# A change to a kernel

A Trainium2 kernel in raw Bass. Each change is traced through the code before it is run; then its result is given, and at the end why.

## The inputs

The reference program's inputs, by name, type and shape:

~~~text
x: float32 [8, 256, 1024]
ctx_4096: float32 [8, 256, 1024]
L0_xattn_Wq: float32 [1024, 1024]
L0_xattn_bq: float32 [1024]
L0_xattn_Wk: float32 [1024, 1024]
L0_xattn_bk: float32 [1024]
L0_ffn_gate_q: int32 [3584, 1024]
L0_ffn_gate_absmax: float32 [57344]
L0_ffn_up_q: int32 [3584, 1024]
L0_ffn_up_absmax: float32 [57344]
L0_ffn_down_q: int32 [1024, 3584]
L0_ffn_down_absmax: float32 [57344]
~~~

## The kernel

This version passes the check below. Parts that the changes do not touch are left out, as marked.

~~~python
from contextlib import ExitStack
import numpy as np
import concourse.bass as bass
from concourse import mybir
ALU = mybir.AluOpType
ACT = mybir.ActivationFunctionType
AX = mybir.AxisListType
F32 = mybir.dt.float32
F16 = mybir.dt.float16
BF16 = mybir.dt.bfloat16
I32 = mybir.dt.int32
P = 128
BANK = 512
BATCH, SEQ, DIM = 8, 256, 1024
HID = 3584
QBLOCK = 64
TOK = BATCH * SEQ
KT = DIM // P
NT = TOK // P
TB = SEQ // P
CH = HID // P
KB = DIM // QBLOCK
MB = HID // QBLOCK
EPS = 1e-5
SCORE_SCALE = float(DIM) ** -0.5
X_SCALE = 1024.0
W_SCALE = 1024.0
# ... lines 28 to 32 left out
P_SCALE = 1024.0
TINY = 1e-15
RSQRT_SEED = 0x5F3759DF
# ... lines 36 to 51 stand in the diff
EVENTS = 12
PERIODS = CH // 2
FIRST_UNITS = 4
UNITS = 6 * CH
LEAD = 2
NBLK = TOK // BANK
Q_RING, P_RING, T_RING = 3, 3, 2
ROW_BANK, COL_BANK = 4, 3
EARLY_UNITS = 3
def unit_of(p, e):
    u = FIRST_UNITS + EVENTS * p + e
    if e < 4:
        return u, 2 * p + 1, (e // 2, e % 2)
    if e < 6:
        return u, 2 * p, (2, e - 4)
    if e < 10:
        return u, 2 * p + 2, ((e - 6) // 2, e % 2)
    return u, 2 * p + 1, (2, e - 10)
# ... lines 70 to 77 left out
def wait(eng, sem, count):
    if not isinstance(count, int) or count > 0:
        eng.wait_ge(sem, count)
PARTS = ((0, 0), (0, 1), (1, 0))
def rsqrt(nc, out, var, guess, tmp, link):
# ... lines 83 to 85 left out
    for _ in range(NEWTON_STEPS):
# ... lines 87 to 90 left out
    yield link(nc.vector.tensor_scalar(out, out, X_SCALE, None, ALU.mult))
class Shared:
    pass
class Units:
    def __init__(self, nc, stack):
        def sb(name, shape, dt):
            return stack.enter_context(nc.sbuf_tensor(name, shape, dt))
# ... lines 98 to 110 stand in the diff
        self.s_wlo = sem("s_wlo")
def load_unit(nc, eng, un, t, u, ring, chunk, kind):
    mat, half = kind
    if mat < 2:
        src = (t.gate_q, t.up_q)[mat][bass.ds(chunk * P, P), half * BANK:(half + 1) * BANK]
        eng.dma_start(un.q[:, ring, :], src).then_inc(un.s_q[ring], 16)
    else:
# ... lines 118 to 158 stand in the diff
    dve.wait_ge(un.s_whi, u + 1)
    nc.vector.scalar_tensor_tensor(out=un.halves[:, ring, 1, :], in0=un.w[:, slot, :], scalar=1.0, in1=un.halves[:, ring, 0, :],
                                   op0=ALU.mult, op1=ALU.subtract).then_inc(un.s_wlo, 1)
def turn_unit(nc, sp, un, u, ring, dst):
    sp.wait_ge(un.s_wlo, u + 1)
    sp.dma_start(dst.rearrange("p a k m -> p (a k) m"), un.halves[:, ring, :, :].rearrange("p a c -> p (a c)"),
                 transpose=True).then_inc(un.s_turned[ring], 16)
def turned_count(u):
    return 16 * (u // T_RING + 1)
def xattn_ffn_kernel(nc, x, ctx, Wq, bq, Wk, bk, gate_q, gate_absmax, up_q, up_absmax, down_q, down_absmax, out):
    with ExitStack() as whole:
        def sb(name, shape, dt):
            return whole.enter_context(nc.sbuf_tensor(name, shape, dt))
# ... lines 172 to 174 left out
        t.gate_absmax, t.up_absmax, t.down_absmax = gate_absmax, up_absmax, down_absmax
# ... lines 176 to 178 left out
        t.y = sb("y", [P, NT, DIM], F32)
        t.xT = sb("xT", [P, NBLK, 2, KT, BANK], F16)
# ... lines 181 to 187 stand in the diff
        t.mv = sb("mv", [P, NT, 2], F32)
        t.rstd = sb("rstd", [P, NT], F32)
# ... lines 190 to 192 left out
        t.ps = whole.enter_context(nc.psum_tensor("ps", [P, 8, BANK], F32))
        un = Units(nc, whole)
# ... lines 195 to 212 left out
def prepare(nc, t, un):
    with ExitStack() as st:
        def sb(name, shape, dt):
            return st.enter_context(nc.sbuf_tensor(name, shape, dt))
        def sem(name):
            return st.enter_context(nc.semaphore(name))
        ps, y = t.ps, t.y
        HALVES = DIM // BANK
# ... lines 221 to 225 left out
        wq = t.xT[:, 0:2].rearrange("p n a k t -> p (n a k t)").bitcast(F32).rearrange("p (k d) -> p k d", k=KT)
# ... lines 227 to 235 left out
        w_in = sb("w_in", [P, 2], F32)
        Sg = sb("Sg", [P, CH], F32)
# ... lines 238 to 249 stand in the diff
            return place.bitcast(F16).rearrange("p (a d) -> p a d", a=2)
        s_split_hi, s_split_lo, s_xsum, s_mean, s_xdev = (sem(n) for n in ("s_split_hi", "s_split_lo", "s_xsum", "s_mean", "s_xdev"))
        A_IN_2 = A_BOUND / (DIM * W_BOUND * W_BOUND)
        s_w = [sem(f"s_w{k}") for k in range(KT)]
# ... lines 254 to 260 stand in the diff
        with nc.Block() as block:
            @block.sync
            def _(sp):
                for k in range(KT):
                    rows = slice(k * P, (k + 1) * P)
                    sp.dma_start(wq[:, k, :], t.Wq[rows, :]).then_inc(s_w[k], 16)
                    sp.dma_start(wk[:, k, 0:BANK], t.Wk[rows, 0:BANK]).then_inc(s_w[k], 16)
                for k in range(KT):
                    sp.dma_start(wk[:, k, BANK:DIM], t.Wk[k * P:(k + 1) * P, BANK:DIM]).then_inc(s_wk2[k], 16)
                for n in range(XQ):
                    tiles = slice(n * NT // XQ, (n + 1) * NT // XQ)
# ... lines 272 to 278 stand in the diff
            def _(act):
                act.dma_start(bqk[:, 0, :], t.bq.rearrange("(k p) -> p k", p=P),
                              allow_slow_non_contiguous=True).then_inc(s_b, 16)
                act.dma_start(bqk[:, 1, :], t.bk.rearrange("(k p) -> p k", p=P),
                              allow_slow_non_contiguous=True).then_inc(s_b, 16)
                for n, chunk, kind in first:
                    load_unit(nc, act, un, t, n, n % Q_RING, chunk, kind)
                def x_sum(i):
                    if i % (NT // XQ) == 0:
                        act.wait_ge(s_x[i * XQ // NT], 16)
                    wait(act, s_xsum, i)
# ... lines 290 to 294 left out
                def hi_parts(h, scale):
                    for n, i in enumerate(BANKS):
                        act.wait_ge(s_acc, h * KT + n + 1)
                        nc.scalar.activation(t.A[:, 0, i, h * BANK:(h + 1) * BANK], ps[:, i, :], ACT.Copy,
                                             scale=scale).then_inc(s_ahi, 1)
# ... lines 300 to 302 left out
                for k in range(KT):
                    wait(act, s_split_lo, k)
                    wait(act, s_rows, k)
                    nc.scalar.activation(wq16(k)[:, 0, :], wq[:, k, :], ACT.Copy, scale=w_in[:, 0:1])
                    nc.scalar.activation(wk16(k)[:, 0, :], wk[:, k, BANK:DIM], ACT.Copy, scale=w_in[:, 1:2]).then_inc(s_split_hi, 1)
# ... lines 308 to 314 left out
                            x_square(i)
                for i in range(4 * (KT - SPLITS_FIRST), NT):
# ... lines 317 to 323 stand in the diff
                nc.gpsimd.memset(t.ident[:, :], 0.0).then_inc(s_id, 1)
                nc.gpsimd.memset(ones[:, :], 1.0).then_inc(s_id, 1)
                pool.wait_ge(s_id, 2)
                nc.gpsimd.affine_select(out=t.ident[:, :], in_=t.ident[:, :], compare_op=ALU.not_equal, fill=1.0, base=0,
                                        pattern=[[-1, P]], channel_multiplier=1).then_inc(s_id, 1)
                pool.wait_ge(s_top, 1)
# ... lines 330 to 338 stand in the diff
            def _(pe):
                for k in range(KT):
                    pe.wait_ge(s_w[k], 32)
                    for i in BANKS:
                        last = nc.tensor.matmul(ps[:, i, :], wq[:, k, i * P:(i + 1) * P], wk[:, k, 0:BANK], start=k == 0, stop=k == KT - 1)
# ... lines 344 to 360 left out
                pe.wait_ge(s_sums, 1)
# ... lines 362 to 367 left out
            def _(dve):
                done = [0]
                def link(op):
                    done[0] += 1
                    op.then_inc(s_self, 1)
                    dve.wait_ge(s_self, done[0])
# ... lines 374 to 387 left out
                def unit_scales():
                    dve.wait_ge(s_abs, 48)
                    for n, (S, s) in enumerate(((Sg, t.sg), (Su, t.su))):
                        link(nc.vector.tensor_reduce(S[:, :], s[:, :, :], axis=AX.X, op=ALU.max, apply_absolute_value=True))
                        link(nc.vector.tensor_scalar(S[:, :], S[:, :], TINY, None, ALU.max))
                        link(nc.vector.reciprocal(Rs[:, :], S[:, :]))
# ... lines 394 to 411 stand in the diff
                    dve.wait_ge(s_w[k], 32)
                    nc.vector.tensor_reduce(wmax[:, 0, k:k + 1], wq[:, k, :], axis=AX.X, op=ALU.max, apply_absolute_value=True)
                    nc.vector.tensor_reduce(wmax[:, 1, k:k + 1], wk[:, k, 0:BANK], axis=AX.X, op=ALU.max, apply_absolute_value=True)
                for k in range(KT):
                    dve.wait_ge(s_wk2[k], 16)
                    last = nc.vector.tensor_reduce(wmax[:, 2, k:k + 1], wk[:, k, BANK:DIM], axis=AX.X, op=ALU.max,
                                                   apply_absolute_value=True)
# ... lines 419 to 421 left out
                dve.wait_ge(s_b, 32)
                nc.vector.tensor_reduce(top[:, 4:5], bqk[:, 0, :], axis=AX.X, op=ALU.max, apply_absolute_value=True)
                nc.vector.tensor_scalar(top[:, 2:4], top[:, 2:4], TINY, None, ALU.max).then_inc(s_top, 1)
# ... lines 425 to 435 left out
                for k in range(KT):
# ... lines 437 to 445 left out
                    if k == SPLITS_FIRST:
                        dve.wait_ge(s_xsum, NT)
                        nc.vector.tensor_scalar(t.mv[:, :, 0], xsum[:, :], 1.0 / DIM, None, ALU.mult)
# ... lines 449 to 456 stand in the diff
                dve.wait_ge(s_keys, 16)
                nc.vector.tensor_reduce(t.kmax[:, :], t.keys[:, :, :], axis=AX.XY, op=ALU.max,
                                        apply_absolute_value=True).then_inc(s_kmax, 1)
                dve.wait_ge(s_xdev, NT)
                link(nc.vector.tensor_scalar(t.mv[:, :, 1], xdev[:, :], 1.0 / DIM, None, ALU.mult))
                for _ in rsqrt(nc, t.rstd[:, :], t.mv[:, :, 1], t.guess[:, :], t.var[:, :], link):
# ... lines 463 to 467 left out
def attend(nc, t, un):
    with ExitStack() as st:
        def sb(name, shape, dt):
            return st.enter_context(nc.sbuf_tensor(name, shape, dt))
        def sem(name):
            return st.enter_context(nc.semaphore(name + "_a"))
# ... lines 474 to 490 left out
        mx, row, top, neg = (sb(n, [P, TB], F32) for n in ("mx", "row", "top_s", "neg"))
        stats = sb("stats2", [P, TB, 2, 6], F32)
        s_keys = sem("s_keys")
        s_kmax, s_kall, s_kin, s_khi, s_klo, s_ktlo, s_rlo, s_ptlo, s_out = (
            sem(n) for n in ("s_kmax", "s_kall", "s_kin", "s_khi", "s_klo", "s_ktlo", "s_rlo", "s_ptlo", "s_attout"))
        s_xn, s_dot, s_t, s_xhi, s_xlo, s_kev, s_r, s_rev, s_scores, s_neg, s_probs = (
            sem(n) for n in ("s_xn", "s_dot", "s_t", "s_xhi", "s_xlo", "s_kev", "s_r", "s_rev", "s_scores", "s_neg", "s_probs"))
        s_pt, s_ptev, s_att, s_y, s_bn, s_stats, s_ln, s_bias, s_self = (
            sem(n) for n in ("s_pt", "s_ptev", "s_att", "s_y", "s_bn", "s_stats", "s_ln", "s_bias", "s_self"))
        HALVES = DIM // BANK
        XG = TB * HALVES
# ... lines 502 to 510 left out
            return un.wgu[:, 0, u // 2, u % 2]
# ... lines 512 to 518 stand in the diff
            if isinstance(b, int) and b == BATCH:
                return yn[:, i % 2, cols], [t.xT[:, 0, part, 4 * h:4 * h + 4, i * P:(i + 1) * P] for part in range(2)]
            return xn[:, i, cols], [xnT[:, part, 4 * h:4 * h + 4, i * P:(i + 1) * P] for part in range(2)]
        def batches(eng_loop, step):
            step(0, 0)
            with eng_loop(0, (BATCH - 2) // 2) as j:
# ... lines 525 to 527 left out
        with nc.Block() as block:
            @block.sync
            def _(sp):
                def load(b, parity):
                    sp.wait_ge(s_ktlo, XG * b)
                    sp.dma_start(keys[:, :, :], t.ctx_t[bass.ds(b, 1)].rearrange("o p t d -> p (o t) d")).then_inc(s_keys, 16)
                for u, chunk, kind in later[:Q_RING]:
                    load_unit(nc, sp, un, t, u, u % Q_RING, chunk, kind)
                for u in range(EARLY_UNITS):
                    turn_unit(nc, sp, un, u, u % T_RING, unit_dest(u))
                with nc.sync.Fori(0, (BATCH - 2) // 2) as j:
                    load(2 * j + 1, 1)
                    load(2 * j + 2, 0)
                for u, chunk, kind in later[Q_RING:]:
                    sp.wait_ge(un.s_act, OPS * (u - Q_RING + 1))
                    load_unit(nc, sp, un, t, u, u % Q_RING, chunk, kind)
                load(BATCH - 1, 1)
                turn_unit(nc, sp, un, EARLY_UNITS, EARLY_UNITS % T_RING, unit_dest(EARLY_UNITS))
            @block.gpsimd
            def _(pool):
                def reduce_max(b):
                    pool.wait_ge(s_kmax, b)
                    nc.gpsimd.tensor_tensor(spare[:, :], kmax[:, :], kmax[:, :], ALU.subtract)
                    nc.gpsimd.partition_all_reduce(kall[:, :], kmax[:, :], P, bass.bass_isa.ReduceOp.max).then_inc(s_kall, 1)
                def step(b, parity):
                    first = isinstance(b, int) and b == 0
                    for o in range(KT):
                        pool.wait_ge(s_rev, KT * b + o + 1)
                        nc.gpsimd.tensor_tensor(RT[:, 1, o, :], R32[:, o % R_RING, :], RT[:, 0, o, :], ALU.subtract).then_inc(s_rlo, 1)
                        if o in SCALE_AT[1::2]:
                            i = (o - SCALE_AT[0]) // 2
# ... lines 559 to 569 stand in the diff
            @block.tensor
            def _(pe):
# ... lines 572 to 582 left out
                def finish(b, parity):
                    pe.wait_ge(s_ptlo, b + 1)
                    pe.wait_ge(s_klo, TB * (b + 1))
                    for i in range(TB):
                        for h in range(HALVES):
# ... lines 588 to 590 left out
                            todo = [(k, a, c) for k in range(TB) for a, c in PARTS]
# ... lines 592 to 617 left out
                def step(b, parity):
                    first = isinstance(b, int) and b == 0
# ... lines 620 to 659 left out
            def _(act):
                def x_hi(b, g):
                    act.wait_ge(s_t, 2 * XG * b + g + 1)
                    if isinstance(b, int) and b == BATCH and g == 0:
                        act.wait_ge(s_klo, TB * BATCH)
                    nc.scalar.copy(x_group(b, g)[1][0], ps[:, g % 2, :].rearrange("p (k t) -> p k t", k=4)).then_inc(s_xhi, 1)
                def step(b, parity):
                    first = isinstance(b, int) and b == 0
                    last_one = isinstance(b, int) and b == BATCH - 1
                    for o in range(KT):
                        act.wait_ge(s_r, KT * b + o + 1)
                        wait(act, s_rlo, KT * b + o - R_RING + 1)
                        nc.scalar.activation(R32[:, o % R_RING, :], ps[:, 2 + o % 2, 0:SEQ], ACT.Identity, scale=t.a_out[:, 0:1],
                                             bias=t.query_col[:, o:o + 1])
                        nc.scalar.activation(RT[:, 0, o, :], ps[:, 2 + o % 2, 0:SEQ], ACT.Identity, scale=t.a_out[:, 0:1],
                                             bias=t.query_col[:, o:o + 1]).then_inc(s_rev, 1)
                        if o in SCALE_AT:
# ... lines 677 to 680 left out
                            else:
                                nc.scalar.activation(keys[:, i, :], keys[:, i, :], ACT.Copy, scale=k_in[:, 0:1]).then_inc(s_khi, 1)
                        if o == PROBS_AT and not first:
                            turned_probs(b - 1)
                        if o == PROBS_AT and first:
                            for u in range(2, EARLY_UNITS):
                                split_hi(nc, act, un, u, u % P_RING, u % T_RING, turned_count(u))
                        if o in KEYS_AT:
                            g = o - KEYS_AT[0]
                            i, h = g // HALVES, g % HALVES
                            act.wait_ge(s_t, 2 * XG * b + XG + g + 1)
# ... lines 692 to 700 stand in the diff
                    for g in range(len(X_FINISH)):
                        x_hi(b + 1, g)
                    for i in range(TB):
                        x_hi(b + 1, len(X_FINISH) + i)
                        act.wait_ge(s_neg, TB * b + i + 1)
                        nc.scalar.activation(probs[:, i, :], ps[:, 4 + i, 0:SEQ], ACT.Exp, bias=neg[:, i:i + 1],
                                             scale=exp_out[:, parity:parity + 1], accum_out=sums[:, i:i + 1]).then_inc(s_probs, 1)
                def turned_probs(b):
                    act.wait_ge(s_pt, b + 1)
                    nc.scalar.activation(probsT[:, 0, :, :].rearrange("p k t -> p (k t)"), ps[:, 4, :], ACT.Copy,
                                         scale=P_SCALE).then_inc(s_ptev, 1)
# ... lines 712 to 722 left out
            def _(dve):
                LINKS = 6 * TB + 2
                seen = [0]
                def link(b, op):
                    seen[0] += 1
                    op.then_inc(s_self, 1)
                    dve.wait_ge(s_self, LINKS * b + seen[0])
# ... lines 730 to 760 left out
                def key_max(b):
                    dve.wait_ge(s_keys, 16 * b)
                    nc.vector.tensor_reduce(kmax[:, :], keys[:, :, :], axis=AX.XY, op=ALU.max,
                                            apply_absolute_value=True).then_inc(s_kmax, 1)
# ... lines 765 to 824 left out
                def statistics(b):
# ... lines 826 to 831 left out
                    nc.vector.tensor_copy(t.all_stats[:, bass.ds(TB * b, TB), :, :], stats[:, :, :, :]).then_inc(s_stats, 1)
                def step(b, parity):
                    first = isinstance(b, int) and b == 0
# ... lines 835 to 841 left out
                    if last_one:
                        split_lo(nc, dve, un, EARLY_UNITS, EARLY_UNITS % P_RING, EARLY_UNITS % T_RING)
                        scales_of_most()
                        normalise_y(0)
                        normalise_y(1)
                    elif not first:
# ... lines 848 to 854 stand in the diff
                                pass
                        keys_lo(b, g)
                        if first and g == 0:
                            dve.wait_ge(s_bias, 1)
                            bias_dots(0, 0)
                        if first and g == 1:
# ... lines 861 to 905 left out
def feed_forward(nc, t, un):
    with ExitStack() as st:
        def sb(name, shape, dt):
            return st.enter_context(nc.sbuf_tensor(name, shape, dt))
        def sem(name):
            return st.enter_context(nc.semaphore(name + "_f"))
# ... lines 912 to 921 left out
        HALVES = DIM // BANK
# ... lines 923 to 926 left out
        XG = HALVES * NT // NBLK
        def weights_of(chunk_odd, down_parity, kind):
            mat, half = kind
# ... lines 930 to 940 left out
        def ahead(p, e, lead=LEAD):
            return (p, e + lead) if e + lead < EVENTS else (p + 1, e + lead - EVENTS)
        def exists(p, e):
            if isinstance(p, int) and p >= PERIODS:
                return False
            return has_unit(p, e)
        def count(p, e):
            u = FIRST_UNITS + EVENTS * p + e
            return u - 4 if isinstance(p, int) and p == PERIODS - 1 and e >= 10 else u
        def periods(eng_loop, period):
            period(0, 0)
            with eng_loop(0, (PERIODS - 2) // 2) as j:
                period(2 * j + 1, 1)
                period(2 * j + 2, 0)
# ... lines 955 to 960 stand in the diff
            return t.xT[:, n, part, 4 * half:4 * half + 4, i * P:(i + 1) * P]
        def next_x(p, e):
            return range((e + 1) * XG, (e + 2) * XG) if isinstance(p, int) and p == 0 and e < NBLK - 1 else ()
        with nc.Block() as block:
            @block.sync
            def _(sp):
                def load(u, ring, pair, chunk, kind):
                    if kind != (2, 0):
                        sp.wait_ge(un.s_act, OPS * (u + pair - Q_RING + 1))
                    load_unit(nc, sp, un, t, u, ring, chunk, kind)
                def load_of(p, e):
                    _, chunk, kind = unit_of(p, e)
                    u = count(p, e)
                    if not exists(p, e - 1) and kind == (2, 0):
                        sp.wait_ge(un.s_act, OPS * (u - Q_RING + 1))
                    load(u, slot_number(u, e) % Q_RING, e in (3, 9), chunk, kind)
                def turn(p, parity, e):
                    first = isinstance(p, int) and p == 0
                    if e == 0 and not first:
                        sp.wait_ge(s_u, NBLK * 2 * p)
                    if e == 6:
                        sp.wait_ge(s_u, NBLK * (2 * p + 1))
                    if e == 10 and not first:
                        sp.wait_ge(s_down, OUT * p)
# ... lines 985 to 997 left out
                for tiles in STORES:
                    sp.wait_ge(s_y, OUT * (PERIODS - 1) + (start + tiles) * HALVES)
                    sp.dma_start(t.out_t[:, start:start + tiles, :], y[:, start:start + tiles, :]).then_inc(s_out, 16)
                    start += tiles
# ... lines 1002 to 1012 stand in the diff
                    pool.wait_ge(s_hhi, b + 1)
                    cols = slice(n * BANK, (n + 1) * BANK)
                    s = slot_of(odd, parity)
# ... lines 1016 to 1038 stand in the diff
                    if not isinstance(u, int):
                        t_count = t_count + 16 * (EVENTS // T_RING) * p
                    split_hi(nc, act, un, u, k % P_RING, k % T_RING, t_count)
                def silu(p, e):
# ... lines 1043 to 1045 left out
                    wait(act, s_hlo, b - 1)
                    if e == 0:
                        act.wait_ge(s_gate, p + 1)
                    nc.scalar.activation(act_buf[:, n % 2, :], ps[:, 2 + n % 2, :], ACT.Silu,
                                         scale=gate_now[:, odd:odd + 1]).then_inc(s_silu, 1)
                def hidden_hi(p, parity, e):
                    odd, n = block_of(p, e)
                    act.wait_ge(s_h, NBLK * (2 * p + odd) + n + 1)
                    nc.scalar.copy(h[:, slot_of(odd, parity), 0, n * BANK:(n + 1) * BANK], act_buf[:, n % 2, :]).then_inc(s_hhi, 1)
# ... lines 1055 to 1076 stand in the diff
                def norm(i):
                    wait(dve, s_xt, HALVES * (i - 1) - XG)
                    nc.vector.tensor_scalar(xn[:, i % 2, :], y[:, i, :], t.mv[:, i, 0:1], t.rstd[:, i:i + 1],
                                            ALU.subtract, ALU.mult).then_inc(s_xn, 1)
                def x_lo(n):
                    dve.wait_ge(s_xhi, n - XG + 1)
# ... lines 1083 to 1095 left out
                def add_down(p, n):
# ... lines 1097 to 1099 left out
                    nc.vector.scalar_tensor_tensor(out=y[:, i, cols], in0=ps[:, 6 + n % 2, :], scalar=t.y_out[:, 0:1],
                                                   in1=y[:, i, cols], op0=ALU.mult, op1=ALU.add).then_inc(s_y, 1)
                def period(p, parity):
                    wait(dve, s_silu, 2 * NBLK * p)
                    nc.vector.tensor_copy(gate_now[:, :], t.gate_out[:, bass.ds(2 * p, 2)]).then_inc(s_gate, 1)
                    for e in range(EVENTS):
                        if exists(p, e):
                            weights_lo(p, e)
                        p2, e2 = ahead(p, e)
# ... lines 1109 to 1115 stand in the diff
                                    for _ in late:
# ... lines 1117 to 1123 stand in the diff
                            for n in range(OUT // 4):
                                add_down(p - 1, down_of(p, e) * OUT // 4 + n)
                                next(todo, None)
                        for _ in todo:
# ... lines 1128 to 1131 left out
                def link(op):
                    seen[0] += 1
                    op.then_inc(s_self, 1)
                    dve.wait_ge(s_self, seen[0])
# ... lines 1136 to 1152 left out
            def _(pe):
# ... lines 1154 to 1166 left out
                def gate_up(p, e):
# ... lines 1168 to 1170 left out
                    groups = iter(next_x(p, e))
# ... lines 1172 to 1182 left out
                def down(p, parity, n):
# ... lines 1184 to 1186 left out
                    todo = [(s, a, c) for s in (slot_of(0, parity), slot_of(1, parity)) for a, c in PARTS]
# ... lines 1188 to 1222 left out
def kernel(**inputs):
# ... lines 1224 to 1226 left out
    arrays, args = {}, []
    for name in _INS:
        a = np.ascontiguousarray(inputs[name])
        arrays[f"in_{name}"] = a
        args.append(nc.dram_tensor(f"in_{name}", a.shape, mybir.dt.from_np(a.dtype), kind="ExternalInput").ap())
    args.append(nc.dram_tensor("out_0", (BATCH, SEQ, DIM), F32, kind="ExternalOutput").ap())
# ... lines 1233 to 1235 left out
~~~

## The check

Each version is built for the chip and then run in the instruction-level simulator with its race detector on. The run must end, and the outputs must be finite and agree with the reference within bounds. A version can fail by a data race, a semaphore race, a deadlock, NaN or inf, wrong values, a read of memory that it has not written, or a refusal by the build. The simulator fills memory that was never written with NaN and refuses most reads of bytes that still belong to an earlier tile. The race detector takes semaphore waits and drains, with what follows from them, as order. Queue order serves between TensorE's matmuls and transposes, except in the row-tile case below; on another engine it does not order a compute instruction's write after an earlier compute instruction's read, whatever the distance. It also counts as data races, when nothing orders them, two engines on one PSUM bank and 32-partition quadrant, reads included; two matmuls from different row tiles of one tiling mode into one bank and quadrant; and two Pool instructions in which different Q7 cores both read or both write the same 16 partitions, the cores being counted from each operand's start partition. A wait on an engine's compute instruction covers its earlier compute instructions. Most reads of SBUF or PSUM bytes last written under another tensor's name are refused, padding included.

## Change 1, to the kernel above

~~~diff
--- before.py
+++ after.py
@@ -36,16 +36,18 @@
 NEWTON_STEPS = 3
 ZERO_CODE = 7.0
 FACTORS = [
-    (0.16843146085739136, -2.5078866481781006, 0.005980083718895912),
-    (0.16843146085739136, -1.8140839338302612, 0.1702844202518463),
-    (0.16843146085739136, -2.2222657203674316, 0.07722912728786469),
-    (0.16843144595623016, -0.31645941734313965, 0.07142763584852219),
-    (0.16843146085739136, -0.7382349967956543, 0.15366360545158386),
-    (0.16843147575855255, -1.310221791267395, 0.17072737216949463),
-    (0.16843146085739136, -0.024128910154104233, 0.005195258650928736),
+    ([(0.13333334028720856, -0.6359373331069946), (1.0, -1.8498919010162354)], -3.845786255654402),
+    ([(0.13333334028720856, -0.42463418841362), (1.0, -1.6254229545593262)], 0.47254418803059156),
+    ([(0.13333332538604736, -0.8548705577850342), (1.0, -0.7889454364776611), (1.0, -0.2129720002412796)], 0.16474547817920235),
+    ([(0.13333334028720856, -1.0502116680145264), (1.0, -1.040198802947998), (0.7122480869293213, -0.3756430447101593)],
+     -0.29121193344383817),
 ]
+SQUARES = [(0, 0), (1, 0), (0, 1), (1, 1), (2, 0), (3, 0), (2, 1), (3, 1), (2, 2), (3, 2)]
+READY = [max(n for n, (f, _) in enumerate(SQUARES) if f == i) + 1 for i in range(len(FACTORS))]
 NF = len(FACTORS)
-OPS = NF + 1
+OPS = len(SQUARES)
+STEPS = NF + 1
+SQ_RING = 4
 GU_EVENT = {0: (0, 0), 1: (0, 1), 2: (0, 2), 3: (0, 3), 8: (1, 0), 9: (1, 1), 10: (1, 2), 11: (1, 3)}
 FIRST_GU_EVENT = {0: (0, 0), 1: (0, 1), 2: (0, 2), 3: (0, 3), 4: (1, 0), 6: (1, 1), 8: (1, 2), 10: (1, 3)}
 DOWN_EVENT = {4: 0, 5: 1, 6: 2, 7: 3}
@@ -98,13 +100,12 @@
         def sem(name):
             return stack.enter_context(nc.semaphore(name))
         self.q = sb("q", [P, Q_RING, BANK], I32)
-        self.sq = sb("sq", [P, 2, BANK], F32)
+        self.sq = sb("sq", [P, SQ_RING, BANK], F32)
         self.w = sb("w", [P, P_RING, BANK], F32)
         self.halves = sb("halves", [P, T_RING, 2, BANK], F16)
         self.wgu = sb("wgu", [P, 2, 2, 2, 2, 4, P], F16)
         self.s_q = [sem(f"s_q{i}") for i in range(Q_RING)]
         self.s_act = sem("s_act")
-        self.s_scaled = sem("s_scaled")
         self.s_fac = sem("s_fac")
         self.s_turned = [sem(f"s_turned{i}") for i in range(T_RING)]
         self.s_whi = sem("s_whi")
@@ -118,41 +119,40 @@
         src = t.down_q.rearrange("(k p) (c m) -> p k c m", p=P, m=P)[:, 4 * half:4 * half + 4, bass.ds(chunk, 1), :]
         src = src.rearrange("p k o m -> p k (o m)")
         eng.dma_start(un.q[:, ring, :].rearrange("p (k m) -> p k m", k=4), src).then_inc(un.s_q[ring], 16)
-def scale_unit(nc, pool, un, t, u, slot, chunk, kind):
+def look_up(nc, act, un, u, ring, q_count, ops):
+    for i in ops:
+        f, level = SQUARES[i]
+        a, b = FACTORS[f][0][level]
+        place = un.sq[:, f % SQ_RING, :]
+        if i == 0:
+            act.wait_ge(un.s_q[ring], q_count)
+        if level == 0:
+            wait(act, un.s_fac, STEPS * (u - 1) + f + 2)
+            nc.scalar.activation(place, un.q[:, ring, :], ACT.Square, bias=b, scale=a).then_inc(un.s_act, 1)
+        else:
+            act.wait_ge(un.s_act, OPS * u + SQUARES.index((f, level - 1)) + 1)
+            nc.scalar.activation(place, place, ACT.Square, bias=b, scale=a).then_inc(un.s_act, 1)
+def factors(nc, dve, un, t, u, slot, ring, q_count, chunk, kind):
     mat, half = kind
-    pool.wait_ge(un.s_act, OPS * u + 1)
     if mat < 2:
-        tile = un.w[:, slot, :].rearrange("p (b j) -> p b j", j=QBLOCK)
         s = (t.sg, t.su)[mat][:, bass.ds(chunk, 1), half * KB // 2:(half + 1) * KB // 2]
         s = s.rearrange("p o b -> p (o b)").rearrange("p (b j) -> p b j", j=1).broadcast_to([P, KB // 2, QBLOCK])
     else:
-        tile = un.w[:, slot, :].rearrange("p (k b j) -> p k b j", k=4, j=QBLOCK)
-        s = t.sd[:, 4 * half:4 * half + 4, bass.ds(chunk * 2, 2)]
-        s = s.rearrange("p k (b j) -> p k b j", j=1).broadcast_to([P, 4, 2, QBLOCK])
-    nc.gpsimd.tensor_tensor(tile, tile, s, ALU.mult).then_inc(un.s_scaled, 1)
-def look_up(nc, act, un, u, slot, ring, q_count, even, ops):
-    for i in ops:
-        if i == 0:
-            act.wait_ge(un.s_q[ring], q_count)
-            wait(act, un.s_wlo, u - P_RING + 1)
-            nc.scalar.activation(un.w[:, slot, :], un.q[:, ring, :], ACT.Copy, bias=-ZERO_CODE).then_inc(un.s_act, 1)
-        else:
-            wait(act, un.s_fac, NF * u + i - 2)
-            a, b, _ = FACTORS[i - 1]
-            nc.scalar.activation(un.sq[:, (i - even) % 2, :], un.q[:, ring, :], ACT.Square, bias=b,
-                                 scale=a).then_inc(un.s_act, 1)
-def factors(nc, dve, un, u, slot, even):
+        s = t.sd[:, bass.ds(chunk, 1), 4 * half:4 * half + 4, :]
+        s = s.rearrange("p o k b -> p (o k b)").rearrange("p (b j) -> p b j", j=1).broadcast_to([P, 8, QBLOCK])
+    dve.wait_ge(un.s_q[ring], q_count)
+    wait(dve, un.s_wlo, u - P_RING + 1)
+    nc.vector.scalar_tensor_tensor(out=un.w[:, slot, :].rearrange("p (b j) -> p b j", j=QBLOCK), in0=un.q[:, ring, :].rearrange("p (b j) -> p b j", j=QBLOCK), scalar=-ZERO_CODE,
+                                   in1=s, op0=ALU.add, op1=ALU.mult).then_inc(un.s_fac, 1)
+    yield
     for i in range(NF):
-        if i == 0:
-            dve.wait_ge(un.s_scaled, u + 1)
-        else:
-            dve.wait_ge(un.s_fac, NF * u + i)
-        dve.wait_ge(un.s_act, OPS * u + i + 2)
-        nc.vector.scalar_tensor_tensor(out=un.w[:, slot, :], in0=un.sq[:, (i + 1 - even) % 2, :], scalar=FACTORS[i][2],
+        dve.wait_ge(un.s_fac, STEPS * u + i + 1)
+        dve.wait_ge(un.s_act, OPS * u + READY[i])
+        nc.vector.scalar_tensor_tensor(out=un.w[:, slot, :], in0=un.sq[:, i % SQ_RING, :], scalar=FACTORS[i][1],
                                        in1=un.w[:, slot, :], op0=ALU.add, op1=ALU.mult).then_inc(un.s_fac, 1)
         yield
 def split_hi(nc, act, un, u, slot, ring, t_count):
-    act.wait_ge(un.s_fac, NF * (u + 1))
+    act.wait_ge(un.s_fac, STEPS * (u + 1))
     wait(act, un.s_turned[ring], t_count - 16)
     nc.scalar.copy(un.halves[:, ring, 0, :], un.w[:, slot, :]).then_inc(un.s_whi, 1)
 def split_lo(nc, dve, un, u, slot, ring):
@@ -181,7 +181,7 @@
         t.ident = sb("ident", [P, P], F32)
         t.sg = sb("sg", [P, CH, KB], F32)
         t.su = sb("su", [P, CH, KB], F32)
-        t.sd = sb("sd", [P, KT, MB], F32)
+        t.sd = sb("sd", [P, CH, KT, 2], F32)
         t.gate_out = sb("gate_out", [P, CH], F32)
         t.up_out = sb("up_out", [P, CH], F32)
         t.y_out = sb("y_out", [P, 1], F32)
@@ -238,12 +238,13 @@
         Su = sb("Su", [P, CH], F32)
         Rs = sb("Rs", [P, CH], F32)
         wmax = sb("wmax", [P, 3, KT], F32)
+        sd_rows = sb("sd_rows", [P, KT, MB], F32)
         top = sb("top", [P, 5], F32)
         topall = sb("topall", [P, 5], F32)
         rtop = sb("rtop", [P, 4], F32)
         sums = un.wgu[:, 1, :, :, :, :, :].rearrange("p m h a k c -> p (m h a k c)").bitcast(F32).rearrange("p (m d) -> p m d", m=2)
         def wq16(k):
-            place = un.sq[:, :, :].rearrange("p a b -> p (a b)") if k == 0 else wq[:, k - 1, :]
+            place = un.sq[:, 0:2, :].rearrange("p a b -> p (a b)") if k == 0 else wq[:, k - 1, :]
             return place.bitcast(F16).rearrange("p (a d) -> p a d", a=2)
         def wk16(k):
             place = un.w[:, P_RING - 1, :] if k == 0 else wk[:, k - 1, BANK:DIM]
@@ -254,7 +255,7 @@
         s_wk2 = [sem(f"s_wk2{k}") for k in range(KT)]
         s_x = [sem(f"s_x{k}") for k in range(XQ)]
         s_split_used, s_keys, s_kmax, s_rows = (sem(n) for n in ("s_split_used", "s_keys", "s_kmax", "s_rows"))
-        s_b, s_abs, s_id, s_scales, s_sums = (sem(n) for n in ("s_b", "s_abs", "s_id", "s_scales", "s_sums"))
+        s_b, s_abs, s_id, s_sums = (sem(n) for n in ("s_b", "s_abs", "s_id", "s_sums"))
         s_acc, s_ahi, s_alo, s_top, s_topall, s_ain, s_self = (
             sem(n) for n in ("s_acc", "s_ahi", "s_alo", "s_top", "s_topall", "s_ain", "s_self"))
         first = [(n, 0, (n // 2, n % 2)) for n in range(EARLY_UNITS)]
@@ -272,7 +273,7 @@
                     sp.dma_start(y[:, tiles, :], t.x_t[:, tiles, :]).then_inc(s_x[n], 16)
                 sp.dma_start(t.sg[:, :, :], t.gate_absmax.rearrange("(c p b) -> p c b", p=P, b=KB)).then_inc(s_abs, 16)
                 sp.dma_start(t.su[:, :, :], t.up_absmax.rearrange("(c p b) -> p c b", p=P, b=KB)).then_inc(s_abs, 16)
-                sp.dma_start(t.sd[:, :, :], t.down_absmax.rearrange("(k p b) -> p k b", p=P, b=MB)).then_inc(s_abs, 16)
+                sp.dma_start(sd_rows[:, :, :], t.down_absmax.rearrange("(k p b) -> p k b", p=P, b=MB)).then_inc(s_abs, 16)
                 sp.wait_ge(s_split_used, 3)
                 sp.dma_start(t.keys[:, :, :], t.ctx_t[0]).then_inc(s_keys, 16)
             @block.scalar
@@ -317,7 +318,7 @@
                     x_square(i)
                 act.wait_ge(s_split_used, 1)
                 for n, chunk, kind in first:
-                    look_up(nc, act, un, n, n % P_RING, n % Q_RING, 16 * (n // Q_RING + 1), n % 2 == 0, range(OPS))
+                    look_up(nc, act, un, n, n % Q_RING, 16 * (n // Q_RING + 1), range(OPS))
                 hi_parts(1, A_IN_2)
             @block.gpsimd
             def _(pool):
@@ -330,9 +331,6 @@
                 nc.gpsimd.partition_all_reduce(topall[:, 2:5], top[:, 2:5], P, bass.bass_isa.ReduceOp.max).then_inc(s_topall, 1)
                 pool.wait_ge(s_top, 2)
                 nc.gpsimd.partition_all_reduce(topall[:, 0:2], top[:, 0:2], P, bass.bass_isa.ReduceOp.max).then_inc(s_topall, 1)
-                pool.wait_ge(s_scales, 1)
-                for n, chunk, kind in first:
-                    scale_unit(nc, pool, un, t, n, n % P_RING, chunk, kind)
                 pool.wait_ge(s_kmax, 1)
                 nc.gpsimd.partition_all_reduce(t.kall[:, :], t.kmax[:, :], P, bass.bass_isa.ReduceOp.max)
             @block.tensor
@@ -394,18 +392,18 @@
                         link(nc.vector.tensor_scalar(Rs[:, :], Rs[:, :], W_SCALE, None, ALU.mult))
                         link(nc.vector.tensor_tensor(s[:, :, :], s[:, :, :],
                                                      Rs[:, :].rearrange("p (c o) -> p c o", o=1).broadcast_to([P, CH, KB]), ALU.mult))
-                    nc.vector.tensor_scalar(t.gate_out[:, :], Sg[:, :], 1.0 / (X_SCALE * W_SCALE), None,
-                                            ALU.mult).then_inc(s_scales, 1)
+                    nc.vector.tensor_scalar(t.gate_out[:, :], Sg[:, :], 1.0 / (X_SCALE * W_SCALE), None, ALU.mult)
                     link(nc.vector.tensor_tensor(Rs[:, :], Sg[:, :], Su[:, :], ALU.mult))
                     link(nc.vector.tensor_reduce(top[:, 0:1], Rs[:, :], axis=AX.X, op=ALU.max))
-                    link(nc.vector.tensor_reduce(top[:, 1:2], t.sd[:, :, :], axis=AX.XY, op=ALU.max, apply_absolute_value=True))
+                    link(nc.vector.tensor_reduce(top[:, 1:2], sd_rows[:, :, :], axis=AX.XY, op=ALU.max, apply_absolute_value=True))
                     nc.vector.tensor_scalar(top[:, 1:2], top[:, 1:2], TINY, None, ALU.max).then_inc(s_top, 1)
                 def down_scales():
                     dve.wait_ge(s_topall, 2)
                     link(nc.vector.reciprocal(rtop[:, 0:2], topall[:, 0:2]))
                     nc.vector.tensor_scalar(t.up_out[:, :], Su[:, :], rtop[:, 0:1], H_BOUND_SCALE / (X_SCALE * W_SCALE),
                                             ALU.mult, ALU.mult)
-                    nc.vector.tensor_scalar(t.sd[:, :, :], t.sd[:, :, :], rtop[:, 1:2], W_SCALE, ALU.mult, ALU.mult)
+                    nc.vector.tensor_scalar(t.sd[:, :, :, :].rearrange("p c k b -> p k c b"), sd_rows[:, :, :].rearrange("p k (c b) -> p k c b", b=2),
+                                            rtop[:, 1:2], W_SCALE, ALU.mult, ALU.mult)
                     link(nc.vector.tensor_scalar(t.y_out[:, :], topall[:, 0:1], topall[:, 1:2], None, ALU.mult))
                     nc.vector.tensor_scalar(t.y_out[:, :], t.y_out[:, :], 1.0 / (H_BOUND_SCALE * W_SCALE), None, ALU.mult)
                 for k in range(KT):
@@ -449,8 +447,8 @@
                         nc.vector.tensor_scalar(minus_mean[:, :], xsum[:, :], -1.0 / DIM, None, ALU.mult).then_inc(s_mean, 1)
                 unit_scales()
                 down_scales()
-                for n, _, _ in first:
-                    for _ in factors(nc, dve, un, n, n % P_RING, n % 2 == 0):
+                for n, chunk, kind in first:
+                    for _ in factors(nc, dve, un, t, n, n % P_RING, n % Q_RING, 16 * (n // Q_RING + 1), chunk, kind):
                         pass
                 link(nc.vector.tensor_tensor(prod[:, :], bqk[:, 0, :], bqk[:, 1, :], ALU.mult))
                 nc.vector.reduce_sum(bsum[:, :], prod[:, :], axis=AX.X).then_inc(s_sums, 1)
@@ -512,7 +510,7 @@
         later = [unit_of(0, n - FIRST_UNITS) if n >= FIRST_UNITS else (n, 0, (n // 2, n % 2))
                  for n in range(EARLY_UNITS, FIRST_UNITS + LEAD)]
         LATER = {0: later[:2], BATCH - 1: later[2:]}
-        FACTORS_AT = {0: (NF, 1, 2, 2), BATCH - 1: (3, 1, 1, 1)}
+        FACTORS_AT = {0: (STEPS, 1, 2, 0), BATCH - 1: (3, 0, 0, 0)}
         def x_group(b, g):
             i, h = g // HALVES, g % HALVES
             cols = slice(h * BANK, (h + 1) * BANK)
@@ -559,11 +557,6 @@
                             pool.wait_ge(s_khi, TB * b + i + 1)
                             nc.gpsimd.tensor_tensor(keys16[:, parity, 1, i, :], keys[:, i, :], keys16[:, parity, 0, i, :],
                                                     ALU.subtract).then_inc(s_klo, 1)
-                        units = LATER.get(b, ()) if isinstance(b, int) else ()
-                        for n in range(o * len(units), (o + 1) * len(units)):
-                            if n % OPS == 0:
-                                u, chunk, kind = units[n // OPS]
-                                scale_unit(nc, pool, un, t, u, u % P_RING, chunk, kind)
                     if not (isinstance(b, int) and b == BATCH - 1):
                         reduce_max(b + 1)
                 batches(nc.gpsimd.Fori, step)
@@ -692,9 +685,9 @@
                             nc.scalar.copy(keysT[:, 0, 4 * h:4 * h + 4, i * P:(i + 1) * P],
                                            ps[:, g % 2, :].rearrange("p (k t) -> p k t", k=4)).then_inc(s_kev, 1)
                         units = LATER.get(b, ()) if isinstance(b, int) else ()
-                        for n in range(o * len(units), (o + 1) * len(units)):
+                        for n in range(o * OPS * len(units) // KT, (o + 1) * OPS * len(units) // KT):
                             u = units[n // OPS][0]
-                            look_up(nc, act, un, u, u % P_RING, u % Q_RING, 16 * (u // Q_RING + 1), u % 2 == 0, (n % OPS,))
+                            look_up(nc, act, un, u, u % Q_RING, 16 * (u // Q_RING + 1), (n % OPS,))
                         if last_one and o == 0:
                             split_hi(nc, act, un, EARLY_UNITS, EARLY_UNITS % P_RING, EARLY_UNITS % T_RING,
                                      turned_count(EARLY_UNITS))
@@ -848,7 +841,8 @@
                         normalise(b + 1)
                         bias_dots(b + 1, 1 - parity)
                     units = LATER.get(b, ()) if isinstance(b, int) else ()
-                    todo = (0 for u, _, _ in units for _ in factors(nc, dve, un, u, u % P_RING, u % 2 == 0))
+                    todo = (0 for u, chunk, kind in units
+                            for _ in factors(nc, dve, un, t, u, u % P_RING, u % Q_RING, 16 * (u // Q_RING + 1), chunk, kind))
                     for g in range(XG):
                         if units:
                             for _, _ in zip(range(FACTORS_AT[b][g]), todo):
@@ -955,6 +949,13 @@
             period(PERIODS - 1, (PERIODS - 1) % 2)
         def slot_number(u, e):
             return u if isinstance(u, int) else FIRST_UNITS + e
+        def loaded(p, e):
+            u = count(p, e)
+            k = slot_number(u, e)
+            q_count = 16 * (k // Q_RING + 1)
+            if not isinstance(u, int):
+                q_count = q_count + 16 * (EVENTS // Q_RING) * p
+            return k % Q_RING, q_count
         def x_part(n, part):
             i, half = n // HALVES, n % HALVES
             i, n = i % (BANK // P), i // (BANK // P)
@@ -1002,11 +1003,6 @@
                 sp.wait_ge(s_out, 16 * len(STORES))
             @block.gpsimd
             def _(pool):
-                def scale(p, e):
-                    if exists(p, e):
-                        _, chunk, kind = unit_of(p, e)
-                        u = count(p, e)
-                        scale_unit(nc, pool, un, t, u, slot_number(u, e) % P_RING, chunk, kind)
                 def hidden_lo(p, parity, e):
                     odd, n = block_of(p, e)
                     b = NBLK * (2 * p + odd) + n
@@ -1016,23 +1012,14 @@
                     nc.gpsimd.tensor_tensor(h[:, s, 1, cols], act_buf[:, n % 2, :], h[:, s, 0, cols], ALU.subtract).then_inc(s_hlo, 1)
                 def period(p, parity):
                     for e in range(EVENTS):
-                        scale(*ahead(p, e, LEAD + 1))
                         if block_of(p, e):
                             hidden_lo(p, parity, e)
-                scale(0, LEAD)
                 periods(nc.gpsimd.Fori, period)
             @block.scalar
             def _(act):
                 def x_hi(n):
                     act.wait_ge(s_xt, n - XG + 1)
                     nc.scalar.copy(x_part(n, 0), ps[:, 6 + n % 2, :].rearrange("p (k t) -> p k t", k=4)).then_inc(s_xhi, 1)
-                def unit_args(p, e):
-                    u = count(p, e)
-                    k = slot_number(u, e)
-                    q_count = 16 * (k // Q_RING + 1)
-                    if not isinstance(u, int):
-                        q_count = q_count + 16 * (EVENTS // Q_RING) * p
-                    return u, k % P_RING, k % Q_RING, q_count, e % 2 == 0
                 def weights_hi(p, e):
                     u, k = count(p, e), slot_number(count(p, e), e)
                     t_count = turned_count(k)
@@ -1055,22 +1042,19 @@
                 def period(p, parity):
                     for e in range(EVENTS):
                         p2, e2 = ahead(p, e)
-                        args = unit_args(p2, e2) if exists(p2, e2) else None
+                        args = (count(p2, e2), *loaded(p2, e2)) if exists(p2, e2) else None
                         groups = next_x(p, e)
                         if exists(p, e):
                             weights_hi(p, e)
                         for i in range(OPS):
                             if i == OPS // 2 and block_of(p, e):
                                 silu(p, e)
-                            if args and i > 0:
+                            if args:
                                 look_up(nc, act, un, *args, (i,))
-                            if groups:
+                            if i < len(groups):
                                 x_hi(groups[i])
-                        if exists(*ahead(p, e, LEAD + 1)):
-                            look_up(nc, act, un, *unit_args(*ahead(p, e, LEAD + 1)), (0,))
                         if block_of(p, e):
                             hidden_hi(p, parity, e)
-                look_up(nc, act, un, *unit_args(0, LEAD), (0,))
                 periods(nc.scalar.Fori, period)
             @block.vector
             def _(dve):
@@ -1109,7 +1093,7 @@
                         todo = iter(())
                         if exists(p2, e2):
                             u = count(p2, e2)
-                            todo = factors(nc, dve, un, u, slot_number(u, e2) % P_RING, e2 % 2 == 0)
+                            todo = factors(nc, dve, un, t, u, slot_number(u, e2) % P_RING, *loaded(p2, e2), *unit_of(p2, e2)[1:])
                         for n in next_x(p, e):
                             if n % HALVES == 0 and n // HALVES + 1 < NT:
                                 if n // HALVES + 1 == NT - 2 * TB:
@@ -1117,7 +1101,8 @@
                                         pass
                                 norm(n // HALVES + 1)
                             x_lo(n)
-                            next(todo, None)
+                            if n % XG < 3:
+                                next(todo, None)
                             for _, _ in zip(range(LATE_STEPS), late):
                                 pass
                         if down_of(p, e) is not None:
~~~

### Trace

1. Hunks in order.
 - Constants: `FACTORS` becomes four nested squares, `SQUARES` lists ten ScalarE ops, `OPS` = 10, `STEPS` = 5, `SQ_RING` = 4.
 - `Units`: `un.sq` grows to 4 slots; `s_scaled` goes.
 - `scale_unit` (Pool) goes. `look_up` now fills only `un.sq`. `factors` (VectorE) gains a first step that reads `un.q` and the scales and writes `un.w`. `split_hi` waits in `STEPS`.
 - `t.sd` becomes `[P, CH, KT, 2]`; `sd_rows` is new in `prepare`; `s_scales` and the Pool scaling go.
 - `attend`: Pool scaling goes, look-ups are respread, `FACTORS_AT` changes.
 - `feed_forward`: `loaded` is new, Pool scaling goes, ScalarE and VectorE event loops change.

2. Arithmetic. Code 15: the squared terms plus constants are -3.84567, 1.205887, 0.168334 and -0.160125; times 8 this gives 1.0000. Code 0: -1.756386, 2.560884, 0.208674 and -0.152203; times -7 this gives -1.0000. Code 7 gives 0 through `scalar=-ZERO_CODE`. The table looks right at its ends and its zero.

3. Square counts. `READY` comes out as [3, 4, 9, 10]. For unit 3, factor 2 waits for `s_act` >= 39, which is `(2, 2)` at index 8. In-place levels wait for their predecessor: `(3, 2)` at index 9 waits for 10u+8, and `(3, 1)` is index 7. These close.

4. Does ScalarE overwrite `sq[f]` before VectorE has read it for the previous unit? Level 0 waits for 5(u-1)+f+2. VectorE's step 0 makes 5(u-1)+1 and factor f makes 5(u-1)+f+2, so the read is covered. For u=0 the counts are at most 0 and `wait` skips them.

5. Scale operands. For gate and up, `[P, 8, 64]` meets a `KB // 2` = 8 block broadcast. For down, `p (o k b)` also gives 8, in the order k, b, matching the (k m) layout of `un.q` with two blocks per m. `sd_rows` with (c b) writes the same order into `t.sd`. The operands are in SBUF and VectorE converts the int32 stream, so the types are legal.

6. Writers in `prepare`. `sd_rows` is loaded under its own name, and `s_abs` >= 48 precedes `unit_scales`. `t.sg` and `t.su` end in a `link`. `t.sd` has no increment, but the first three units are gate and up. `un.w[:, 2]` doubles as `wk16(0)`: does VectorE write it too early? Unit 2's first step follows its waits on `s_act` for units 0 and 1, and ScalarE issued those after `act.wait_ge(s_split_used, 1)`. `sq[:, 0:2]` keeps the same guard. Whether that semaphore marks TensorE's last read is in left-out lines, but the guard is the old one.

7. Removed Pool blocks. `s_scales` and `s_scaled` lose both writer and waiter. The last reduce in `prepare` still waits for `s_kmax`, which VectorE raises after `dve.wait_ge(s_topall, 2)`, so the two reduces are separated. No orphaned wait is visible.

8. `attend`, batch 0: units 3 and 4 give 20 look-ups, n from o*20//8. VectorE's five steps at g=0 need ops 0 to 9, reached at o=3, where the old eight ops also ended. At g=2 factor 1 of unit 4 needs n=13, inside o=5's 12..14; the old requirement also fell in o=5. Batch 7: factor 1 of unit 5 needs op 3, at o=3 as before. The drain of leftover steps is in left-out lines. No new cycle appears.

9. `feed_forward`, event with `next_x`: eight groups fit into ten iterations. VectorE's factor 0 after `x_lo(1)` needs op 2, which ScalarE issues right after `x_hi(1)`; factor 1 after `x_lo(2)` needs op 3, right after `x_hi(2)`. `silu` now follows `x_hi(4)` instead of preceding it; the TensorE interleaving is left out, but no printed wait closes a loop. Ring and count: e=2, p=0 gives k=6, ring 0, count 48, the third load of that ring. Correct.

10. `un.w` reuse: step 0 waits for `s_wlo` >= u-2, so unit u-3 is fully split. Closed.

11. `un.q` reuse: who holds back the DMA that refills a slot until the new VectorE read is done? The guard is `sp.wait_ge(un.s_act, OPS * (u + pair - Q_RING + 1))`. For unit 9, ring 0, this is `s_act` >= 70, meaning that ScalarE finished unit 6's look-ups. The old kernel read `un.q` only on ScalarE, so that sufficed. Now `in0=un.q[:, ring, :]` of unit 6 is read on VectorE with `.then_inc(un.s_fac, 1)`, making 31.

12. Can ScalarE's count imply s_fac 31? Unit 6's latest `s_fac` wait is f=3: 5*5+5 = 30, the last step of unit 5. Level 1 and 2 squares wait only for `s_act`. In event 0 `silu` adds `s_gate`, but `s_gate` is raised before `weights_lo` and before unit 6's step 0. So `s_act` = 70 is reachable with the read of `un.q[:, 0, :]` pending, and the refill is not ordered after it by its own wait.

13. Can SP's earlier waits cover it? `turn_unit` waits for `s_wlo` >= u+1. VectorE's order per event is `weights_lo(e)` and then `factors(e+2)`, so a turn of unit e covers reads up to unit e+1. Refilling unit e+5 (replacing e+2) after it is uncovered; refilling e+4 is covered. The SP order is in left-out lines. The `pair` argument moves the wait of events 3 and 9 one unit on, and the (2, 0) load then issues with no wait of its own; that fits back-to-back issue, in which the second refill comes before the turn that would protect it.

14. `attend`'s loads of units 3 to 5 follow the prepare block whose VectorE program reads units 0 to 2, and `later[Q_RING:]` is empty. That place closes if the block's end is a join.

15. Space: `un.sq` adds 4096 bytes and `sd_rows` 1792 during `prepare` only. The totals cannot be formed.

16. Weighing. Arithmetic, counts, layout and progress hold. The one open fault is the refill of `un.q` in `feed_forward`: its printed guard counts only ScalarE while VectorE has become a reader. An unseen SP order could supply the missing edge. The forecast is a data race, DMA write against VectorE read of `q`, with a real chance that the SP turns cover it.

Verdict before the run: it fails with a data race (chance of passing: 40 in 100).

### Result

The version failed with a data race.

~~~text
RaceCondition: Single-core race (core 0)
WRITE(q) without proper synchronization with prior op READ(q) which is DVE instruction #641, but this WRITE is only synchronized with DVE instructions through #640. The current op is SDMA packets on HWDGE queue of SP (qSPDynamicHW) engines 0,1,2,3,4,5,6,7,8,9,10,11,12,13,14,15 (#56 on engine 0).
Prior Instruction I-6730 : DVE TensorScalarPtr wait:S[s_wlo]>=7 out=[dt.float32@w_set:[[1536, 128], [1, 512]]] in=[dt.int32@q_set:[[1536, 128], [1, 512]], -7, dt.float32@sd_set+8:[[448, 128], [1, 8], [0, 64]]] op0=AluOpType.add reverse0=False op1=AluOpType.mult reverse1=False apply_transpose=False is_tensor_scalar_addr=False is_scalar_tensor_tensor=True is_tensor_tensor_scan=False negate_second_output=False  update:S[s_fac]++1
Current Instruction I-3768 :  SP DMACopy wait:S[s_act]>=100 out=[dt.int32@q_set:[[1536, 128], [1, 512]]] in=[dt.int32@in_L0_ffn_up_q_set+262144:[[1024, 128], [1, 512]]] queue=qSPDynamicHW mode=Copy oob_is_err=True cce_op=AluOpType.bypass single_packet=False ant_dge_precooked=True  update:S[s_q0]+=16
~~~

## Trying a fix

Step 11 found it. The write waiting for `s_act` >= 100 refills ring 0 for unit 12. The unordered DVE read is unit 9's first factor step (`s_wlo` >= 7), raising `s_fac` to 46. Every `sp` refill guard, the empty `later[Q_RING:]` loop's included, needs that count.

~~~diff
--- before.py
+++ after.py
@@ -539,4 +539,5 @@
                 for u, chunk, kind in later[Q_RING:]:
                     sp.wait_ge(un.s_act, OPS * (u - Q_RING + 1))
+                    sp.wait_ge(un.s_fac, STEPS * (u - Q_RING) + 1)
                     load_unit(nc, sp, un, t, u, u % Q_RING, chunk, kind)
                 load(BATCH - 1, 1)
@@ -969,4 +970,5 @@
                     if kind != (2, 0):
                         sp.wait_ge(un.s_act, OPS * (u + pair - Q_RING + 1))
+                        sp.wait_ge(un.s_fac, STEPS * (u + pair - Q_RING) + 1)
                     load_unit(nc, sp, un, t, u, ring, chunk, kind)
                 def load_of(p, e):
@@ -975,4 +977,5 @@
                     if not exists(p, e - 1) and kind == (2, 0):
                         sp.wait_ge(un.s_act, OPS * (u - Q_RING + 1))
+                        sp.wait_ge(un.s_fac, STEPS * (u - Q_RING) + 1)
                     load(u, slot_number(u, e) % Q_RING, e in (3, 9), chunk, kind)
                 def turn(p, parity, e):
~~~

Unit 12 now also waits for `s_fac` >= 46, exactly the quoted read; the `pair` term covers both refills of events 3 and 9. The old look-ups already made `s_act` imply later factor steps of the same unit, so the new wait should close no cycle. No space is added. The remaining risk is a second race, hidden until now, where the removed Pool scaling supplied an order in left-out code. Chance of passing: 85 in 100.

The patched version passed the check.

The run confirms that the added `s_fac` waits close the race and that no second fault stood behind it; the patched version was not run on a chip. It cures the fault and undoes no part of the change: all that it gives up is a refill of `un.q` ahead of VectorE's read. The wait in the `later[Q_RING:]` loop is never issued, so that guard did not need the count, and the one in `load_of` was not tested alone. That the new waits close no cycle rests on the run, because the order of SP's loads and turns stands in left-out lines.

## Why change 1 failed

The rule comes from the message and from the Trainium skill's big-picture page: engines run in parallel and only semaphores order them, so a refill needs an order after every engine that reads the slot. In the passing kernel only ScalarE read `un.q`, and its `s_act` count covered that. A chip would be harmed too if VectorE lagged, because the new codes would replace those still being read (not run).

The trace in hindsight. Steps 11 and 13 decided it: VectorE became a reader that `s_act` does not count, and the SP turns do not cover it.

Step 12 is likely false where it says "`s_act` = 70 is reachable" with unit 6's read pending. `x_hi(12)` in event 0 waits for `s_xt` >= 5, which likely needs `norm(6)`, issued after unit 6's step 0, and `look_up` 5 to 9 follow it. TensorE's wait is left out. Unit 9's look-ups and factor steps are issued in event 3, where `next_x` is empty, so nothing of this kind covers its read.

Step 13's issue order on SP was a guess; the result settles that no turn covered the read. Step 14's empty `later[Q_RING:]` is right.

To carry over. When a change gives a ring buffer a reader on another engine, check that each refill is ordered after that engine's read of the slot, by a wait on its count or through other waits. Where it rests on incidental waits, test them also in events where side work such as `next_x` has ended.
